# Graph transformer layer with linear attention, edge aggregation and two-expert feed-forward

A Trainium2 kernel in raw Bass, and a series of changes to it. Each change is traced through the code, then its result is given.

The kernel normalizes 49 tiles of 128 rows, splits each value into a high and a low F16 half, and keeps the turned tiles in `xT`; the table of rows also goes to DRAM for the edge gathers. A first loop forms the K product of each tile, splits it in turn, and accumulates the products of tiles and K in four PSUM banks. A second loop over tiles runs the query, the edge aggregation through one-hot matmuls, the projections and a second normalization, and a last loop runs two chosen experts over groups of four tiles and the one tile left over. Most large products are three F16 matmul sums, built by `three`. The five engines run as separate programs and are ordered by named semaphores, many with counts derived from tile and step indices.

## The inputs

The reference program's inputs, by name, type and shape:

~~~text
x: float32 [6250, 512]
src: int32 [100000]
dst: int32 [100000]
L0_gnn_W1: float32 [512, 512]
L0_gnn_b1: float32 [512]
L0_gnn_W2: float32 [512, 512]
L0_gnn_b2: float32 [512]
L0_mix_qkv_weight: float32 [1536, 512]
L0_mix_proj_weight: float32 [512, 512]
L0_mix_proj_bias: float32 [512]
L0_ffn_attn_w: float32 [512, 1]
L0_ffn_attn_b: float32 [1]
L0_ffn_gate_w: float32 [512, 8]
L0_ffn_gate_b: float32 [8]
L0_ffn_w1: float32 [8, 512, 256]
L0_ffn_b1: float32 [8, 256]
L0_ffn_w2: float32 [8, 256, 512]
L0_ffn_b2: float32 [8, 512]
~~~

## The kernel

This version passes the check below. Parts that the changes do not touch are left out, as marked.

~~~python
from contextlib import ExitStack
import numpy as np
import concourse.bass as bass
from concourse import mybir
F32, F16, I32, U32, I16 = mybir.dt.float32, mybir.dt.float16, mybir.dt.int32, mybir.dt.uint32, mybir.dt.int16
ALU = mybir.AluOpType
ACT = mybir.ActivationFunctionType
AX = mybir.AxisListType
P = 128
N, D, E = 6250, 512, 100000
HEAD = 32
NE, H = 8, 256
C = D // P
HC = H // P
T = (N + P - 1) // P
TAIL = N - (T - 1) * P
ROWS = T * P
BLOCKS = (E + P - 1) // P
R = 16
U = 4
NULL = U // 2
COLS = (NULL + BLOCKS + (E % P == 0) + R - 1) // R * R
ROUNDS = COLS // R
RG = R // U
OG = 6
GROUPS = COLS // U
CH = (BLOCKS + P - 1) // P
FULL = BLOCKS // P
XI = 6
NS = 3
SKEW = 0
OFF = 3
LEAD = 6
G4 = 4
NG = T // G4
EPS_LN = 1e-5
EPS_ATT = 1e-15
EPS_GATE = 1e-9
SX = 2.0 ** 10
SW = 2.0 ** 14
SK = 2.0 ** -19
SP_ = 2.0 ** 14
LOW = -1e30
FAR = 32767
K_, Q_, W_, M_, W1_, HB_, W2_, V1_ = range(8)
def real(t):
    return not isinstance(t, int) or 0 <= t < T
def after(eng, sem, count):
    if not isinstance(count, int) or count > 0:
        eng.wait_ge(sem, count)
RAW = (9, 15, 21, 27, 33, 45)
WK, WV, PJ, WQ, G1, G2 = range(6)
EDGES = 37
KP = 28
SLOTS = 4
LAYERS = ((1, T, 0), (T, T + 3, None))
STEPS = {i: [(WV, i + 1)] for i in range(-1, 3)}
# ... lines 58 to 63 left out
ORDER = [s for i in sorted(STEPS) for s in STEPS[i]]
STEPS_ALL = len(ORDER)
def norm_slots(i):
    n = LEAD + (3 * (i + 1) + 1) // 2
    return range(n, min(LEAD + (3 * (i + 2) + 1) // 2, T + 2))
# ... lines 69 to 87 left out
def program(nc, x, src, dst, gw1, gb1, gw2, gb2, qkv_w, proj_w, proj_b, attn_w, attn_b, gate_w, gate_b,
            w1, b1, w2, b2, out):
    ctx = ExitStack()
    with ctx:
        def sb(name, shape, dt):
            return ctx.enter_context(nc.sbuf_tensor(name, shape, dt))
        table = nc.dram_tensor("table", (N, 2 * D), F16, kind="Internal").ap()
        x2_dram = nc.dram_tensor("x2_rows", (ROWS, D), F32, kind="Internal").ap()
        pt_dram = nc.dram_tensor("proj_turned", (P, C * D), F32, kind="Internal").ap()
        xT = sb("xT", [P, T, 2 * C, P], F16)
        flat = xT[:, :, :, :].rearrange("p t a n -> p (t a n)").bitcast(F32)
        def slots(first, n):
            return flat[:, first * D:(first + n) * D]
# ... lines 101 to 125 left out
        hT = ring[:, 2 * G4:4 * G4, :].rearrange("p a f -> p (a f)").rearrange(
            "p (b a e c n) -> p b a e c n", b=2, a=2, e=2, c=HC)
        onehot = sb("onehot", [P, OG * U, P], F16)
        oh32 = onehot[:, :, :].rearrange("p a f -> p (a f)").bitcast(F32)
        plb = oh32[:, 0:C * P].rearrange("p (a f) -> p a f", a=C)
# ... lines 131 to 133 left out
        diag_m, diag_end = work[:, 1, 0:P], work[:, 11, 0:2 * P]
        k32, khl, kacc = work[:, 4], [work[:, 5 + b].bitcast(F16) for b in range(2)], work[:, 7]
        x2, xn2, acc, pT_, x_in, w32, xb, ahT_ = (work[:, k] for k in range(8))
        ah = work[:, 8:12]
        ahT, pT = (v.bitcast(F16).rearrange("p (a c n) -> p a c n", a=2, c=C) for v in (ahT_, pT_))
        pre = work[:, 0:4].rearrange("p (b e) f -> p b e f", b=2)
        act2 = work[:, 4:8].rearrange("p (b e) f -> p b e f", b=2)
# ... lines 141 to 147 left out
        ident = sb("ident", [P, P], F32)
        ident16 = sb("ident16", [P, P], F16)
        ones = sb("ones", [P, P], F32)
        hmask = sb("hmask", [P, P], F16)
        iota_t = sb("iota_t", [P, P], F32)
        zero16 = sb("zero16", [P, P], F16)
        ones16 = sb("ones16", [P, P], F16)
        iota16 = sb("iota16", [P, P], F16)
        tile_base = sb("tile_base", [P, T + 1], F32)
        first_i = sb("first_i", [P, T + 2], I32)
        first_block = sb("first_block", [P, T + 1], I32)
        least = sb("least", [P, 4], F32)
        back16 = sb("back16", [P, 1], F16)
        unsorted = sb("unsorted", [P, 1], F32)
        row0 = sb("row0", [P, 1], F32)
# ... lines 163 to 192 left out
        lsum = sb("lsum", [P, 1], F32)
        wp = sb("wp", [P, 1], F32)
        lw = sb("lw", [P, 1], F32)
        gst = sb("gst", [P, 8], F32)
        abb = sb("abb", [P, 1], F32)
        gwt = sb("gwt", [P, C, NE], F32)
        gbb = sb("gbb", [P, NE], F32)
        pld = sb("pld", [P, 8], F32)
        lg = sb("lg", [P, NE], F32)
        gts = sb("gts", [P, NE], F32)
        top = sb("top", [P, 8], F32)
        topi = sb("topi", [P, 8], U32)
        gexp = sb("gexp", [P, 2], F32)
        b1t = sb("b1t", [P, 2, HC], F32)
        bank = [ctx.enter_context(nc.psum_tensor(f"bank{k}", [P, D], F32)) for k in range(8)]
        ps_t = bank[4][:, :].bitcast(F16).rearrange("p (q n) -> p q n", q=2 * C)
        ps_k = ps_q = bank[5]
        ps_agg, ps_deg = bank[6], bank[7]
        ps_o, ps_b, ps_ta, ps_tp, ps_tx = bank[1], bank[2], bank[3], bank[4], bank[0]
        m_bank = [bank[k] for k in (4, 1, 0, 2)]
        names = """consts ident_made dve_chain pool_chain
            edges_loaded biases_loaded biases_added small_loaded awb_loaded floats_made below_made firsts_made
            wk_turned wk_hi wk_lo diag_made spread scales_made steps_turned steps_act steps_dve pt_stored pt_loaded
            mv_made std_made nmr_made xn_made hi_made lo_made
            t_made t_taken k_made k32_made khi_made klo_made kacc_made g_made
            ksum_made ksb_made gt_hi_copied gt_lo_copied vt_made vtm_made m_made mhi_made matrix_split
            arrived released iota_made oh_made oh_used q_made w_made den_made den2_made rec_made p_made turned_ah turned_p
            turned_x2 agg_made dg_made rd_made ah_made ahT_hi ahT_lo pT_hi pT_lo lin_made xa_made x2_made x2_stored
            st2_made mv2_made std2_made rs2_made xn2_made sraw_made sc_made negm_made exp_made
            m_kept l_made accs_made acc_made x2T_hi x2T_lo xb_made x_loaded2
            best_made wp_made lw_made pooled_made plb_made logits_made lg_made gexp_made chosen
            w1_hi w1_lo w2_hi w2_lo b1_loaded b2_loaded
            z_made g32_made h_hi h_lo eo_made pre_made act_made y_made y_half x2g_loaded out_stored turn pool_turn""".split()
        s = {n: ctx.enter_context(nc.semaphore(n)) for n in names}
        wk_loaded = [ctx.enter_context(nc.semaphore(f"wk_loaded{k}")) for k in range(2)]
        w_loaded = [None] + [ctx.enter_context(nc.semaphore(f"w_loaded{k}")) for k in range(1, 6)]
        e_loaded = [ctx.enter_context(nc.semaphore(f"e_loaded{k}")) for k in range(4)]
        x_loaded = [ctx.enter_context(nc.semaphore(f"xin_loaded{k}")) for k in range(XI)]
        row_stored = [ctx.enter_context(nc.semaphore(f"row_stored{k}")) for k in range(NS)]
        slot_loaded = [ctx.enter_context(nc.semaphore(f"slot_loaded{k}")) for k in range(R)]
        block = ctx.enter_context(nc.Block())
        NCONST = 13
        def natural(t):
            if t < T - NS:
                return xT[:, t + OFF].rearrange("p a n -> p (a n)")
            return (work[:, 10], work[:, 11], awb[:, :])[t - (T - NS)].bitcast(F16)
        def stored(eng, t):
            if t >= 0:
                eng.wait_ge(row_stored[t % NS], 16 * (t // NS) + 16)
        def one(a, k):
            return a[:, bass.ds(k, 1), :].rearrange("p a f -> p (a f)")
        def tile(t):
            return xT[:, bass.ds(t, 1), :, :].rearrange("p t a n -> p (t a) n")
        def half_expert(eng, v, e, h):
            rows = w1[bass.ds(v, 1), h * D // 2:(h + 1) * D // 2, :]
            eng.dma_start(w1raw[:, e, h * C // 2:(h + 1) * C // 2], rows.rearrange("a (c p) h -> p (a c) h", p=P)
                          ).then_inc(e_loaded[e], 16)
        def bcast(v, n):
            return v.rearrange("(a n) -> a n", a=1).to_broadcast([P, n])
        @block.sync
        def _(sp):
            def weight(k, w):
                sp.dma_start(raw_w[k], w.rearrange("(a p) f -> p a f", p=P)).then_inc(w_loaded[k], 16)
# ... lines 256 to 284 left out
            for t in range(XI, T + XI):
                if t < T:
                    n = TAIL if t == T - 1 else P
                    sp.wait_ge(s["xn_made"], t - XI + 1)
                    sp.wait_ge(s["hi_made"], t - XI + 1)
                    sp.dma_start(xin[0:n, t % XI, :], x[t * P:t * P + n, :]).then_inc(x_loaded[t % XI], 16)
                if t == 6:
# ... lines 292 to 307 left out
                n = TAIL if r == T - 1 else P
                sp.wait_ge(s["hi_made"], r + 1)
                sp.wait_ge(s["lo_made"], r + 1)
                stored(sp, r - NS)
                sp.dma_start(table[r * P:r * P + n, :], natural(r)[0:n, :]).then_inc(row_stored[r % NS], 16)
            sp.wait_ge(s["firsts_made"], 1)
            passes = sp.value_load(first_i[0:1, T + 1:T + 2], min_val=1, max_val=T)
# ... lines 315 to 364 left out
        def _(pool):
            made = [0]
            def link(ins):
                made[0] += 1
                ins.then_inc(s["pool_chain"], 1)
                pool.wait_ge(s["pool_chain"], made[0])
# ... lines 371 to 390 left out
            for i in range(KP + 1):
                if i == 16:
# ... lines 393 to 395 left out
                    pool.sem_inc(s["biases_added"], 1)
                pool.wait_ge(s["k32_made"], i + 1)
                pool.wait_ge(s["khi_made"], i + 1)
                pool.tensor_tensor(out=khl[i % 2][:, D:2 * D], in0=k32, in1=khl[i % 2][:, 0:D],
                                   op=ALU.subtract).then_inc(s["klo_made"], 1)
                after(pool, s["kacc_made"], i)
                pool.tensor_tensor(out=kacc, in0=kacc, in1=k32, op=ALU.add).then_inc(s["kacc_made"], 1)
            pool.wait_ge(s["firsts_made"], 1)
            pool.wait_ge(s["steps_act"], ORDER.index(("src", 1)) + 1)
# ... lines 405 to 408 left out
            def fetch(n, ap):
                pool.indirect_dma_start(ring[:, n, :], None, table[:, :],
                                        bass.IndirectOffsetOnAxis(ap=ap, axis=0)).then_inc(slot_loaded[n], 16)
# ... lines 412 to 427 left out
        def _(pe):
            mm = nc.tensor.matmul
            def three(out_, wh, wl, mh, ml, n, first=True, last=True, low=None):
                for c in range(n):
                    mm(out_, wh(c), mh(c), start=first and c == 0, stop=False)
                    mm(out_, wh(c), ml(c), start=False, stop=False)
                if low is not None:
                    pe.wait_ge(*low)
                for c in range(n):
                    r = mm(out_, wl(c), mh(c), start=False, stop=last and c == n - 1)
                return r
            def spread(out_, d):
                return mm(out_, ones[:], d, start=True, stop=True)
            pe.wait_ge(s["diag_made"], 1)
            mm(ps_k[:, 0:1], iota_t[:], row0[:], start=True, stop=True).then_inc(s["spread"], 1)
            pe.wait_ge(s["ident_made"], 1)
            pe.wait_ge(wk_loaded[0], 16)
# ... lines 445 to 449 left out
            pe.wait_ge(s["consts"], 2)
            pe.wait_ge(s["diag_made"], 2)
            spread(ps_k[:, 0:P], diag[:, 0:P]).then_inc(s["spread"], 1)
            def prepare(n, kind, c):
                out_ = bank[6 + n % 2]
                after(pe, s["steps_act"], n - 1)
                after(pe, s["steps_dve"], n - 1)
                if kind == "scale":
                    pe.wait_ge(s["diag_made"], 3)
                    r = spread(out_[:, 0:2 * P], diag)
                elif kind in ("dst", "src"):
                    f = (f_dst, f_src)[kind == "src"]
                    pe.wait_ge(s["floats_made"], 1 + (kind == "src"))
                    for k in range(c * C, min(c * C + C, CH)):
                        r = nc.tensor.transpose(out_[:, k % C * P:(k % C + 1) * P], f[:, k, :], ident[:])
                elif kind == "below":
                    pe.wait_ge(s["consts"], NCONST)
                    pe.wait_ge(s["below_made"], 1)
                    for k in range(CH):
                        mm(out_[:, 0:T + 1], ones16[:], below[:, k, :], start=(k == 0), stop=(k == CH - 1))
                    r = mm(out_[:, T + 1:T + 2], ones16[:], back16[:], start=True, stop=True)
                else:
                    pe.wait_ge(w_loaded[kind], 16)
                    for a in range(C):
                        r = nc.tensor.transpose(out_[:, a * P:(a + 1) * P], raw_w[kind][:, a, c * P:(c + 1) * P], ident[:])
                r.then_inc(s["steps_turned"], 1)
            def group(q, t, part=None, f=None):
# ... lines 477 to 486 left out
                def when(cond, k):
                    with pe.If(cond):
                        add(k)
# ... lines 490 to 510 left out
            def blocks_of(t):
                fa = pe.value_load(first_block[0:1, bass.ds(t, 1)], min_val=0, max_val=COLS * T - 1)
                fb = pe.value_load(first_block[0:1, bass.ds(t + 1, 1)], min_val=0, max_val=COLS * T - 1)
                return fa, fb
# ... lines 515 to 523 left out
                with pe.If(a >= b):
                    mm(agg3, zero16[:], zero16[:, None, :].to_broadcast([P, C, P]), start=True, stop=False, skip_group_check=True)
                    mm(ps_deg[:, 0:1], zero16[:], ones16[:, 0:1], start=True, stop=False, skip_group_check=True)
            def agg_last(t, fb):
                group(fb // U, t, "last", fb % U)
                mm(ps_deg[:, 0:1], zero16[:], ones16[:, 0:1], start=False, stop=True, skip_group_check=True
                   ).then_inc(s["agg_made"], 1)
            def aggregate(t):
                fa, fb = blocks_of(t)
                agg_first(t, fa, fb, 0)
                agg_last(t, fb)
            pe.sem_inc(s["released"], RG)
            pe.sem_inc(s["oh_used"], OG)
            n = 0
            for i in range(-1, T + 1):
                t = i + 1
                if t < T:
                    pe.wait_ge(s["lo_made"], t + 1)
                    after(pe, s["t_taken"], t)
                    for q in range(2 * C):
                        r = nc.tensor.transpose(ps_t[:, q, :], natural(t)[:, q * P:(q + 1) * P], ident16[:])
                    r.then_inc(s["t_made"], 1)
                for kind, c in STEPS.get(i, ()):
                    prepare(n, kind, c)
                    n += 1
                if 0 <= i < T:
                    pe.wait_ge(s["t_taken"], i + 1)
                    after(pe, s["k32_made"], i)
                    after(pe, s["khi_made"], i)
                    if i == 0:
                        pe.wait_ge(s["scales_made"], 1)
                        pe.wait_ge(s["wk_hi"], C)
                        pe.wait_ge(s["wk_lo"], C)
                    three(ps_k[:, :], lambda c: xT[:, i, c, :], lambda c: xT[:, i, C + c, :],
                          lambda c: wk[:, 0, c, :], lambda c: wk[:, 1, c, :], C).then_inc(s["k_made"], 1)
                t = i - 1
                if t >= 0:
                    pe.wait_ge(s["klo_made"], t + 1)
                    kh, kl, xs = khl[t % 2][:, 0:D], khl[t % 2][:, D:2 * D], natural(t)
                    for c in range(C):
                        mm(bank[c][:, :], xs[:, c * P:(c + 1) * P], kh, start=(t == 0), stop=False)
                        mm(bank[c][:, :], xs[:, c * P:(c + 1) * P], kl, start=False, stop=False)
                        r = mm(bank[c][:, :], xs[:, D + c * P:D + (c + 1) * P], kh, start=False, stop=(t == T - 1))
                    r.then_inc(s["g_made"], 1)
            def query(t):
                after(pe, s["w_made"], t)
                three(ps_q[:, :], lambda c: tile(t)[:, c, :], lambda c: tile(t)[:, C + c, :],
                      lambda c: wq[:, 0, c, :], lambda c: wq[:, 1, c, :], C).then_inc(s["q_made"], 1)
            pe.wait_ge(s["kacc_made"], T)
            pe.wait_ge(s["t_taken"], T)
            for c in range(C):
                mm(ps_deg[:, 8 + c:9 + c], kacc[:, c * P:(c + 1) * P], ones[:, 0:1], start=True, stop=True)
            mm(bank[4][:, :], ones[:], kacc, start=True, stop=True).then_inc(s["ksum_made"], 1)
            pe.wait_ge(s["k32_made"], T)
            pe.wait_ge(s["khi_made"], T)
            query(0)
            pe.wait_ge(s["gt_hi_copied"], 2)
            pe.wait_ge(s["gt_lo_copied"], 2)
            for j in range(C):
                for c in range(C):
                    r = mm(bank[0][:, j * P:(j + 1) * P], wvT[:, c, j * P:(j + 1) * P], gt32[:, c, j * P:(j + 1) * P],
                           start=(c == 0), stop=(c == C - 1))
            r.then_inc(s["vt_made"], 1)
            pe.wait_ge(s["vtm_made"], 1)
            pe.wait_ge(s["ksb_made"], 1)
# ... lines 589 to 594 left out
            aggregate(SKEW)
            pe.wait_ge(s["diag_made"], 4)
            spread(bank[3][:, 0:P], diag_m).then_inc(s["spread"], 1)
            def layer(i, skew, k):
# ... lines 599 to 605 left out
                if real(t):
# ... lines 607 to 610 left out
                    for c in range(C):
                        r = nc.tensor.transpose(ps_ta[:, c * P:(c + 1) * P], ah[:, (k - 1) % SLOTS, c * P:(c + 1) * P], ident[:])
                    r.then_inc(s["turned_ah"], 1)
                    after(pe, s["p_made"], t + 1)
# ... lines 615 to 617 left out
                    for c in range(C):
                        r = nc.tensor.transpose(ps_tp[:, c * P:(c + 1) * P], w32[:, c * P:(c + 1) * P], ident[:])
                    r.then_inc(s["turned_p"], 1)
                if ahead is not None:
                    agg_first(ahead, fa, fb, 1)
                t = i - 1
                if real(t):
                    after(pe, s["x2_made"], t)
                    if isinstance(t, int) and t == 0:
                        pe.wait_ge(s["matrix_split"], 2)
                    three(ps_o[:, :], lambda c: tile(t)[:, c, :], lambda c: tile(t)[:, C + c, :],
                          lambda c: wg1[:, 0, c, :], lambda c: wg1[:, 1, c, :], C, last=False)
                if ahead is not None:
                    a, b = fa // U, fb // U
# ... lines 632 to 634 left out
                if real(t):
                    after(pe, s["ahT_lo"], t + 1)
                    three(ps_o[:, :], lambda c: ahT[:, 0, c, :], lambda c: ahT[:, 1, c, :],
                          lambda c: wg2[:, 0, c, :], lambda c: wg2[:, 1, c, :], C, first=False)
                if ahead is not None:
                    agg_last(ahead, fb)
                t = i - 1
                if real(t):
                    after(pe, s["pT_lo"], t + 1)
                    if isinstance(t, int) and t == 0:
                        pe.wait_ge(s["matrix_split"], C)
                    three(ps_b[:, :], lambda c: pT[:, 0, c, :], lambda c: pT[:, 1, c, :],
                          lambda c: wm[:, 0, c, :], lambda c: wm[:, 1, c, :], C).then_inc(s["lin_made"], 1)
                t = i - 2
                if real(t):
                    after(pe, s["xn2_made"], t + 1)
                    after(pe, s["x2T_lo"], t)
                    for c in range(C):
                        r = nc.tensor.transpose(ps_tx[:, c * P:(c + 1) * P], xn2[:, c * P:(c + 1) * P], ident[:])
                    r.then_inc(s["turned_x2"], 1)
            layers(pe, layer)
            def warm(n):
                for _ in range(n):
                    mm(bank[7][:, :].rearrange("p (c n) -> p c n", c=C), zero16[:], zero16[:, None, :].to_broadcast([P, C, P]),
                       start=True, stop=True)
            warm(3)
            pe.wait_ge(s["diag_made"], 5)
            spread(bank[2][:, 0:P], diag_end[:, 0:P]).then_inc(s["spread"], 1)
            warm(4)
# ... lines 664 to 674 left out
            warm(24)
            pe.wait_ge(s["diag_made"], 6)
            spread(bank[2][:, 0:P], diag_end[:, 0:P]).then_inc(s["spread"], 1)
            warm(4)
            pe.wait_ge(s["x2T_lo"], T)
            def hidden(g, tiles):
                for b in range(2 * HC):
                    e, hc = b // HC, b % HC
                    low = None
                    if isinstance(g, int) and g == 0:
                        if b == 1:
                            pe.wait_ge(s["diag_made"], 7)
                            spread(bank[4][:, 0:2 * P], diag_end).then_inc(s["spread"], 1)
                        pe.wait_ge(s["w1_hi"], e + 1)
                        low = (s["w1_lo"], e + 1)
                    after(pe, s["g32_made"], 2 * HC * g - 2 * HC + b + 1)
                    xs = xT[:, bass.ds(g * G4, tiles), :, :]
                    three(bank[b][:, 0:tiles * P].rearrange("p (j n) -> p j n", n=P),
                          lambda c: w1s[:, 0, e, c, hc * P:(hc + 1) * P],
                          lambda c: w1s[:, 1, e, c, hc * P:(hc + 1) * P],
                          lambda c: xs[:, :, c, :], lambda c: xs[:, :, C + c, :], C, low=low).then_inc(s["z_made"], 1)
            def outs(g, tiles):
                if isinstance(g, int) and g == 0:
                    pe.wait_ge(s["w2_lo"], 2)
                after(pe, s["h_lo"], 2 * HC * g + 2 * HC)
                for j in range(tiles):
                    for e in range(2):
                        after(pe, s["pre_made"], 2 * (G4 * g + j) - 4 + e + 1)
                        hh = hT[:, bass.ds(g % 2, 1)].rearrange("p b a e c n -> p (b a) e c n")
                        three(bank[4 + 2 * (j % 2) + e][:, :],
                              lambda c: hh[:, 0, e, c, j * P:(j + 1) * P], lambda c: hh[:, 1, e, c, j * P:(j + 1) * P],
                              lambda c: w2s[:, 0, e, c, :], lambda c: w2s[:, 1, e, c, :], HC).then_inc(s["eo_made"], 1)
            hidden(0, G4)
            pe.wait_ge(s["diag_made"], 8)
            spread(bank[4][:, 0:P], diag_end[:, 0:P]).then_inc(s["spread"], 1)
            hidden(1, G4)
            outs(0, G4)
            with pe.Fori(2, NG) as g:
                hidden(g, G4)
                outs(g - 1, G4)
            hidden(NG, 1)
            outs(NG - 1, G4)
            outs(NG, 1)
        @block.scalar
        def _(act):
            F = nc.scalar.activation
            for t in range(XI):
                act.dma_start(xin[:, t, :], x[t * P:(t + 1) * P, :]).then_inc(x_loaded[t], 16)
            def normalize(n):
                t = n - 1
                if 0 <= t < T:
                    act.wait_ge(s["nmr_made"], t + 1)
                    after(act, s["lo_made"], t - 1)
                    F(xn32[:, t % 2, :], xin[:, t % XI, :], ACT.Identity, bias=nmr[:, t % 2], scale=rstd2[:, t % 2]
                      ).then_inc(s["xn_made"], 1)
                    if RAW[WK] <= t + OFF < RAW[WK] + C:
                        act.wait_ge(s["wk_turned"], C)
                    after(act, s["steps_turned"], raw_read(t))
                    F(natural(t)[:, 0:D], xin[:, t % XI, :], ACT.Identity, bias=nmr[:, t % 2], scale=rstd2[:, t % 2]
                      ).then_inc(s["hi_made"], 1)
                t = n
                if t < T:
                    act.wait_ge(s["mv_made"], t + 1)
                    F(std2[:, t % 2], mv2[:, t % 2, 1:2], ACT.Sqrt, bias=epsc[:], scale=1.0 / (SX * SX)
                      ).then_inc(s["std_made"], 1)
            def prepare(n, kind, c):
                act.wait_ge(s["steps_turned"], n + 1)
                from_ = bank[6 + n % 2]
                if kind in ("scale", "below"):
                    act.wait_ge(s["steps_act"], n)
                    act.sem_inc(s["steps_act"], 1)
                elif kind in ("dst", "src"):
                    col = (dst_col, src_col)[kind == "src"]
                    w = min(C * P, BLOCKS - c * C * P)
                    act.wait_ge(s["consts"], NCONST)
                    F(col[:, NULL + c * C * P:NULL + c * C * P + w], from_[:, 0:w], ACT.Copy).then_inc(s["steps_act"], 1)
                elif kind == WV:
                    F(wvT[:, c, :], from_[:, :], ACT.Copy).then_inc(s["steps_act"], 1)
                elif kind == PJ:
                    F(park[:, c, :], from_[:, :], ACT.Copy).then_inc(s["steps_act"], 1)
                else:
                    w, col = {WQ: (wq, Q_), G1: (wg1, W_), G2: (wg2, W_)}[kind]
                    act.wait_ge(s["scales_made"], 2)
                    F(w[:, 0, c, :], from_[:, :], ACT.Copy, scale=scale[:, col:col + 1]).then_inc(s["steps_act"], 1)
                if (kind, c) == (PJ, C - 1):
                    act.wait_ge(s["steps_act"], n + 1)
                    act.dma_start(pt_dram[:, :], park.rearrange("p a f -> p (a f)")).then_inc(s["pt_stored"], 16)
            def keep_ah(t, k):
                act.wait_ge(s["rd_made"], t + 1)
                after(act, s["turned_ah"], t - SLOTS + 1)
                F(ah[:, k % SLOTS, :], ps_agg[:, :], ACT.Copy, scale=rd[:]).then_inc(s["ah_made"], 1)
            act.wait_ge(s["consts"], 2)
            for n in range(LEAD - 1):
                normalize(n)
            act.wait_ge(s["scales_made"], 1)
            for c in range(C):
                act.wait_ge(s["wk_turned"], c + 1)
                F(wk[:, 0, c, :], bank[c][:, :], ACT.Copy, scale=scale[:, K_:K_ + 1]).then_inc(s["wk_hi"], 1)
            normalize(LEAD - 1)
            done = 0
            for i in range(-1, T):
                t = i + 1
                if t < T:
                    act.wait_ge(s["t_made"], t + 1)
                    after(act, s["g_made"], t - OFF + 1)
                    stored(act, t - OFF)
                    F(xT[:, t, :, :], ps_t, ACT.Copy).then_inc(s["t_taken"], 1)
                for n in norm_slots(i):
                    normalize(n)
                for kind, c in STEPS.get(i, ()):
                    prepare(done, kind, c)
                    done += 1
                if i == 14:
                    act.wait_ge(s["edges_loaded"], 144)
                    F(f_dst, raw_dst, ACT.Copy).then_inc(s["floats_made"], 1)
                    F(f_src, raw_src, ACT.Copy).then_inc(s["floats_made"], 1)
                if i >= 0:
                    act.wait_ge(s["k_made"], i + 1)
                    after(act, s["klo_made"], i)
                    after(act, s["kacc_made"], i)
                    F(k32, ps_k[:, :], ACT.Relu, scale=SK).then_inc(s["k32_made"], 1)
                    after(act, s["g_made"], i - 1)
                    F(khl[i % 2][:, 0:D], ps_k[:, :], ACT.Relu, scale=SK).then_inc(s["khi_made"], 1)
            act.wait_ge(s["pt_stored"], 16)
            act.dma_start(pT32.rearrange("p a f -> p (a f)"), pt_dram[:, :]).then_inc(s["pt_loaded"], 16)
            act.wait_ge(s["g_made"], T)
            act.wait_ge(s["klo_made"], T)
            act.wait_ge(s["kacc_made"], T)
            for c in range(2):
                F(gt32[:, c, :], bank[c][:, :], ACT.Copy).then_inc(s["gt_hi_copied"], 1)
            stored(act, T - 1)
            act.dma_start(awb[:], attn_w.rearrange("(a n) b -> a (n b)", a=1).to_broadcast([P, D])
                          ).then_inc(s["awb_loaded"], 16)
            act.wait_ge(s["vt_made"], 1)
            act.dma_start(x_in, x[0:P, :]).then_inc(s["x_loaded2"], 16)
            act.wait_ge(s["scales_made"], 3)
            for j in range(C):
                F(wm[:, 0, j, :], m_bank[j][:, :], ACT.Copy, scale=kscale[:, j:j + 1]).then_inc(s["mhi_made"], 1)
            keep_ah(SKEW, SKEW)
            def layer(i, skew, k):
                t = i - 3
                if real(t):
                    after(act, s["turned_x2"], t + 1)
                    F(tile(t)[:, 0:C, :], ps_tx[:, :].rearrange("p (c n) -> p c n", c=C), ACT.Copy).then_inc(s["x2T_hi"], 1)
                t = i - 2
                if real(t):
# ... lines 821 to 824 left out
                if real(t):
                    after(act, s["turned_ah"], t + 1)
                    F(ahT[:, 0], ps_ta[:, :].rearrange("p (c n) -> p c n", c=C), ACT.Copy).then_inc(s["ahT_hi"], 1)
                    after(act, s["turned_p"], t + 1)
                    F(pT[:, 0], ps_tp[:, :].rearrange("p (c n) -> p c n", c=C), ACT.Copy, scale=SP_).then_inc(s["pT_hi"], 1)
                t = i - 2
                if real(t):
# ... lines 832 to 834 left out
                    after(act, s["acc_made"], t)
                    F(acc, acc, ACT.Copy, scale=e2[:, 0:1]).then_inc(s["accs_made"], 1)
                    after(act, s["x2_stored"], 16 * t)
                    after(act, s["x2_made"], t + 1)
# ... lines 839 to 856 left out
            for e, col in enumerate((W1_, V1_)):
                act.wait_ge(s["scales_made"], 4 + e)
                F(w1s[:, 0, e], w1raw[:, e], ACT.Copy, scale=scale[:, col:col + 1]).then_inc(s["w1_hi"], 1)
            def hidden(g, n):
                for b in range(2 * HC):
                    e, hc = b // HC, b % HC
                    after(act, s["z_made"], 2 * HC * g + b + 1)
                    after(act, s["h_lo"], 2 * HC * g - 2 * HC + b + 1)
                    F(g32[b][:, 0:n], bank[b][:, 0:n], ACT.Gelu, bias=b1t[:, e, hc:hc + 1], scale=mix[:, 3 + 2 * e:4 + 2 * e]
                      ).then_inc(s["g32_made"], 1)
                    after(act, s["g32_made"], 2 * HC * g + b + 1)
                    if isinstance(g, int) and g == 0 and b == 0:
                        act.wait_ge(s["scales_made"], 6)
                    after(act, s["eo_made"], 2 * G4 * g - 2 * G4)
                    hh = hT[:, bass.ds(g % 2, 1)].rearrange("p b a e c n -> p (b a) e c n")
                    F(hh[:, 0, e, hc, 0:n], g32[b][:, 0:n], ACT.Copy, scale=scale[:, HB_:HB_ + 1]).then_inc(s["h_hi"], 1)
            def outs(g, tiles):
                for j in range(tiles):
                    for e in range(2):
                        m = 2 * (G4 * g + j) + e
                        after(act, s["pre_made"], m + 1)
                        after(act, s["y_half"], m - 3)
                        F(act2[:, j % 2, e], pre[:, j % 2, e], ACT.Gelu).then_inc(s["act_made"], 1)
            hidden(0, G4 * P)
            act.wait_ge(s["scales_made"], 7)
            for e in range(2):
                F(w2s[:, 0, e], w2raw[:, e], ACT.Copy, scale=scale[:, W2_:W2_ + 1]).then_inc(s["w2_hi"], 1)
            hidden(1, G4 * P)
            outs(0, G4)
# ... lines 886 to 892 left out
        def _(dve):
            V = nc.vector
            made = [0]
            def link(ins):
                made[0] += 1
                ins.then_inc(s["dve_chain"], 1)
                dve.wait_ge(s["dve_chain"], made[0])
# ... lines 900 to 906 left out
            def largest(raw, col):
                link(V.tensor_reduce(amax[:, col:col + 1], raw, AX.XY, ALU.max, apply_absolute_value=True))
            def on_diagonal(d, cols):
                for k, col in enumerate(cols):
                    link(V.tensor_scalar(d[:, k * P:(k + 1) * P], ident[:], amax[:, col:col + 1], None, ALU.mult))
            def spread_max(a, b, from_):
                link(V.tensor_reduce(gmax[:, a:b], from_.rearrange("p (k n) -> p k n", n=P), AX.X, ALU.max))
            def normalize(n):
                t = n - 1
                if 0 <= t < T:
                    dve.wait_ge(s["std_made"], t + 1)
                    link(V.reciprocal(rs0[:], std2[:, t % 2]))
                    m = rowmask[:] if t == T - 1 else ones[:, 0:1]
                    link(V.tensor_scalar(rstd2[:, t % 2], rs0[:], m, None, ALU.mult))
                    V.tensor_scalar(nmr[:, t % 2], mv2[:, t % 2, 0:1], rstd2[:, t % 2], -1.0, ALU.mult, ALU.mult
                                    ).then_inc(s["nmr_made"], 1)
                t = n - 2
                if 0 <= t < T:
                    dve.wait_ge(s["xn_made"], t + 1)
                    dve.wait_ge(s["hi_made"], t + 1)
                    V.tensor_tensor(natural(t)[:, D:2 * D], xn32[:, t % 2, :], natural(t)[:, 0:D],
                                    ALU.subtract).then_inc(s["lo_made"], 1)
                t = n
                if t < T:
                    dve.wait_ge(x_loaded[t % XI], 16 * (t // XI) + 16)
                    link(V.bn_stats(st6[:], xin[:, t % XI, :]))
                    V.bn_aggr(mv2[:, t % 2], st6[:]).then_inc(s["mv_made"], 1)
            def prepare(n, kind, c):
                dve.wait_ge(s["steps_turned"], n + 1)
                from_ = bank[6 + n % 2]
                if kind == "scale":
                    spread_max(Q_, W_ + 1, from_[:, 0:2 * P])
                    dve.wait_ge(s["steps_dve"], n)
                    dve.sem_inc(s["steps_dve"], 1)
                    powers(Q_, W_ + 1)
                    dve.sem_inc(s["scales_made"], 1)
                elif kind == "below":
                    link(V.tensor_copy(firsts, from_[:, 0:T + 1]))
                    link(V.tensor_scalar(firsts, firsts, float(NULL), None, ALU.add))
                    link(V.tensor_scalar(unsorted[:], from_[:, T + 1:T + 2], 0.0, None, ALU.is_gt))
                    dve.wait_ge(s["steps_dve"], n)
                    dve.sem_inc(s["steps_dve"], 1)
                    link(V.tensor_scalar(uns, uns, float(COLS * T - 1), None, ALU.min))
                    link(V.tensor_tensor(uns, uns, firsts, ALU.subtract))
                    link(V.scalar_tensor_tensor(out=first_block[:], in0=uns, scalar=unsorted[:], in1=firsts,
                                                op0=ALU.mult, op1=ALU.add))
                    link(V.tensor_scalar(first_i[:, 0:T + 1], first_block[:], U.bit_length() - 1, None,
                                         ALU.arith_shift_right))
                    link(V.tensor_scalar(first_i[:, T + 1:T + 2], unsorted[:], float(T - 1), 1.0, ALU.mult, ALU.add))
                    dve.sem_inc(s["firsts_made"], 1)
                elif kind in (WQ, G1, G2):
                    w, col = {WQ: (wq, Q_), G1: (wg1, W_), G2: (wg2, W_)}[kind]
                    dve.wait_ge(s["steps_act"], n + 1)
                    V.scalar_tensor_tensor(out=w[:, 1, c, :], in0=from_[:, :], scalar=scale[:, col:col + 1],
                                           in1=w[:, 0, c, :], op0=ALU.mult, op1=ALU.subtract).then_inc(s["steps_dve"], 1)
                else:
                    after(dve, s["steps_dve"], n)
                    dve.sem_inc(s["steps_dve"], 1)
# ... lines 965 to 987 left out
            def degrees(t):
# ... lines 989 to 992 left out
                V.reciprocal(rd[:], dg[:]).then_inc(s["rd_made"], 1)
            V.memset(row0[:], 0.0).then_inc(s["turn"], 1)
            link(V.memset(iota_t[:, 0:1], 0.0))
            link(V.memset(row0[0:1, :], 1.0))
# ... lines 997 to 1031 left out
            for i in range(-1, T):
# ... lines 1033 to 1047 left out
                if i > KP:
                    dve.wait_ge(s["k32_made"], i + 1)
                    dve.wait_ge(s["khi_made"], i + 1)
                    V.tensor_tensor(khl[i % 2][:, D:2 * D], k32, khl[i % 2][:, 0:D], ALU.subtract
                                    ).then_inc(s["klo_made"], 1)
                    dve.wait_ge(s["kacc_made"], i)
                    V.tensor_tensor(kacc, kacc, k32, ALU.add).then_inc(s["kacc_made"], 1)
            dve.wait_ge(s["g_made"], T)
            V.tensor_copy(gt32[:, 2, :], bank[2][:, :]).then_inc(s["gt_lo_copied"], 1)
            dve.wait_ge(s["ksum_made"], 1)
# ... lines 1058 to 1216 left out
            def expert_max(raw, k, rearrange, to, landed):
                dve.wait_ge(e_loaded[k], landed)
                link(V.tensor_reduce(to, raw.rearrange(rearrange), AX.X, ALU.max, apply_absolute_value=True))
# ... lines 1220 to 1230 left out
            def down(col):
                link(V.tensor_scalar(undo[:, col:col + 1], pow2[:, col:col + 1], 1.0 / SW, None, ALU.mult))
# ... lines 1233 to 1271 left out
            def hidden(g, n):
                for b in range(2 * HC):
                    e, hc = b // HC, b % HC
                    after(dve, s["h_hi"], 2 * HC * g + b + 1)
                    hh = hT[:, bass.ds(g % 2, 1)].rearrange("p b a e c n -> p (b a) e c n")
                    V.scalar_tensor_tensor(out=hh[:, 1, e, hc, 0:n], in0=g32[b][:, 0:n], scalar=scale[:, HB_:HB_ + 1],
                                           in1=hh[:, 0, e, hc, 0:n], op0=ALU.mult, op1=ALU.subtract
                                           ).then_inc(s["h_lo"], 1)
            def outs(g, tiles, hold=False, held=None):
                def add(j):
                    y = x2g[:, bass.ds(g % 2, 1), j, :].rearrange("p a f -> p (a f)")
                    if j == 0:
                        after(dve, s["x2g_loaded"], 16 * g + 16)
                    for e in range(2):
                        m = 2 * (G4 * g + j) + e
                        after(dve, s["act_made"], m + 1)
                        after(dve, s["y_half"], m)
                        r = V.scalar_tensor_tensor(out=y, in0=act2[:, j % 2, e], scalar=gexp[:, e:e + 1], in1=y,
                                                   op0=ALU.mult, op1=ALU.add)
                        r.then_inc(s["y_half"], 1)
                    after(dve, s["y_half"], m + 1)
                    dve.sem_inc(s["y_made"], 1)
                for j in range(tiles):
                    for e in range(2):
                        m = 2 * (G4 * g + j) + e
                        after(dve, s["eo_made"], m + 1)
                        after(dve, s["act_made"], m - 3)
                        V.scalar_tensor_tensor(out=pre[:, j % 2, e], in0=bank[4 + 2 * (j % 2) + e][:, :],
                                               scalar=mix[:, 4:5], in1=b2b[:, e], op0=ALU.mult, op1=ALU.add
                                               ).then_inc(s["pre_made"], 1)
                    if held and j == 0:
                        held()
                    if j:
                        add(j - 1)
                if hold:
                    return lambda: add(tiles - 1)
                add(tiles - 1)
# ... lines 1309 to 1323 left out
_INS = ['x', 'src', 'dst', 'L0_gnn_W1', 'L0_gnn_b1', 'L0_gnn_W2', 'L0_gnn_b2', 'L0_mix_qkv_weight',
        'L0_mix_proj_weight', 'L0_mix_proj_bias', 'L0_ffn_attn_w', 'L0_ffn_attn_b', 'L0_ffn_gate_w',
        'L0_ffn_gate_b', 'L0_ffn_w1', 'L0_ffn_b1', 'L0_ffn_w2', 'L0_ffn_b2']
def kernel(**inputs):
# ... lines 1328 to 1331 left out
    for name in _INS:
        a = np.ascontiguousarray(inputs[name])
        arrays[f"in_{name}"] = a
        args.append(nc.dram_tensor(f"in_{name}", a.shape, mybir.dt.from_np(a.dtype), kind="ExternalInput").ap())
    args.append(nc.dram_tensor("out_x", (N, D), F32, kind="ExternalOutput").ap())
# ... lines 1337 to 1340 left out
~~~

## The check

Each version is built for the chip and then run in the instruction-level simulator with its race detector on. The run must end, and the outputs must be finite and agree with the reference within bounds. A version can fail by a data race (a PSUM bank conflict among them), a semaphore race, a deadlock, NaN or inf, wrong values, a read of memory that it has not written, or a refusal by the build. The simulator fills memory that was never written with NaN and refuses most reads of bytes that still belong to an earlier tile.

## Change 1, to the kernel above

~~~diff
--- before.py
+++ after.py
@@ -205,10 +205,10 @@
         gexp = sb("gexp", [P, 2], F32)
         b1t = sb("b1t", [P, 2, HC], F32)
         bank = [ctx.enter_context(nc.psum_tensor(f"bank{k}", [P, D], F32)) for k in range(8)]
-        ps_t = bank[4][:, :].bitcast(F16).rearrange("p (q n) -> p q n", q=2 * C)
         ps_k = ps_q = bank[5]
         ps_agg, ps_deg = bank[6], bank[7]
         ps_o, ps_b, ps_ta, ps_tp, ps_tx = bank[1], bank[2], bank[3], bank[4], bank[0]
+        k_bank = lambda i: bank[5 - i % 2]
         m_bank = [bank[k] for k in (4, 1, 0, 2)]
         names = """consts ident_made dve_chain pool_chain
             edges_loaded biases_loaded biases_added small_loaded awb_loaded floats_made below_made firsts_made
@@ -230,6 +230,7 @@
         x_loaded = [ctx.enter_context(nc.semaphore(f"xin_loaded{k}")) for k in range(XI)]
         row_stored = [ctx.enter_context(nc.semaphore(f"row_stored{k}")) for k in range(NS)]
         slot_loaded = [ctx.enter_context(nc.semaphore(f"slot_loaded{k}")) for k in range(R)]
+        turned = [ctx.enter_context(nc.semaphore(f"tile_turned{k}")) for k in range(2)]
         block = ctx.enter_context(nc.Block())
         NCONST = 13
         def natural(t):
@@ -536,25 +537,18 @@
             pe.sem_inc(s["oh_used"], OG)
             n = 0
             for i in range(-1, T + 1):
-                t = i + 1
-                if t < T:
-                    pe.wait_ge(s["lo_made"], t + 1)
-                    after(pe, s["t_taken"], t)
-                    for q in range(2 * C):
-                        r = nc.tensor.transpose(ps_t[:, q, :], natural(t)[:, q * P:(q + 1) * P], ident16[:])
-                    r.then_inc(s["t_made"], 1)
                 for kind, c in STEPS.get(i, ()):
                     prepare(n, kind, c)
                     n += 1
                 if 0 <= i < T:
-                    pe.wait_ge(s["t_taken"], i + 1)
-                    after(pe, s["k32_made"], i)
-                    after(pe, s["khi_made"], i)
+                    pe.wait_ge(turned[i % 2], 16 * (i // 2) + 16)
+                    after(pe, s["k32_made"], i - 1)
+                    after(pe, s["khi_made"], i - 1)
                     if i == 0:
                         pe.wait_ge(s["scales_made"], 1)
                         pe.wait_ge(s["wk_hi"], C)
                         pe.wait_ge(s["wk_lo"], C)
-                    three(ps_k[:, :], lambda c: xT[:, i, c, :], lambda c: xT[:, i, C + c, :],
+                    three(k_bank(i)[:, :], lambda c: xT[:, i, c, :], lambda c: xT[:, i, C + c, :],
                           lambda c: wk[:, 0, c, :], lambda c: wk[:, 1, c, :], C).then_inc(s["k_made"], 1)
                 t = i - 1
                 if t >= 0:
@@ -570,7 +564,7 @@
                 three(ps_q[:, :], lambda c: tile(t)[:, c, :], lambda c: tile(t)[:, C + c, :],
                       lambda c: wq[:, 0, c, :], lambda c: wq[:, 1, c, :], C).then_inc(s["q_made"], 1)
             pe.wait_ge(s["kacc_made"], T)
-            pe.wait_ge(s["t_taken"], T)
+            pe.wait_ge(s["khi_made"], T - 1)
             for c in range(C):
                 mm(ps_deg[:, 8 + c:9 + c], kacc[:, c * P:(c + 1) * P], ones[:, 0:1], start=True, stop=True)
             mm(bank[4][:, :], ones[:], kacc, start=True, stop=True).then_inc(s["ksum_made"], 1)
@@ -737,6 +731,13 @@
                     act.wait_ge(s["mv_made"], t + 1)
                     F(std2[:, t % 2], mv2[:, t % 2, 1:2], ACT.Sqrt, bias=epsc[:], scale=1.0 / (SX * SX)
                       ).then_inc(s["std_made"], 1)
+            def turn(t):
+                if t < T:
+                    act.wait_ge(s["hi_made"], t + 1)
+                    act.wait_ge(s["lo_made"], t + 1)
+                    after(act, s["g_made"], t - OFF + 1)
+                    stored(act, t - OFF)
+                    act.dma_start_transpose(xT[:, t, :, :], natural(t)).then_inc(turned[t % 2], 16)
             def prepare(n, kind, c):
                 act.wait_ge(s["steps_turned"], n + 1)
                 from_ = bank[6 + n % 2]
@@ -773,12 +774,9 @@
             normalize(LEAD - 1)
             done = 0
             for i in range(-1, T):
-                t = i + 1
-                if t < T:
-                    act.wait_ge(s["t_made"], t + 1)
-                    after(act, s["g_made"], t - OFF + 1)
-                    stored(act, t - OFF)
-                    F(xT[:, t, :, :], ps_t, ACT.Copy).then_inc(s["t_taken"], 1)
+                if i < 0:
+                    turn(0)
+                    turn(1)
                 for n in norm_slots(i):
                     normalize(n)
                 for kind, c in STEPS.get(i, ()):
@@ -792,9 +790,10 @@
                     act.wait_ge(s["k_made"], i + 1)
                     after(act, s["klo_made"], i)
                     after(act, s["kacc_made"], i)
-                    F(k32, ps_k[:, :], ACT.Relu, scale=SK).then_inc(s["k32_made"], 1)
+                    F(k32, k_bank(i)[:, :], ACT.Relu, scale=SK).then_inc(s["k32_made"], 1)
                     after(act, s["g_made"], i - 1)
-                    F(khl[i % 2][:, 0:D], ps_k[:, :], ACT.Relu, scale=SK).then_inc(s["khi_made"], 1)
+                    F(khl[i % 2][:, 0:D], k_bank(i)[:, :], ACT.Relu, scale=SK).then_inc(s["khi_made"], 1)
+                    turn(i + 2)
             act.wait_ge(s["pt_stored"], 16)
             act.dma_start(pT32.rearrange("p a f -> p (a f)"), pt_dram[:, :]).then_inc(s["pt_loaded"], 16)
             act.wait_ge(s["g_made"], T)
~~~

The change replaces the TensorEngine transposes and Scalar copies that filled `xT` with DMA transposes counted on the two `turned` semaphores, and alternates the K product between `bank[5]` and `bank[4]`. Two things are to be checked: whether each `turned` wait proves that its own tile has landed in `xT`, and whether every read of a bank through `k_bank` ends before that bank is written again.

`turn(0)` and `turn(1)` are issued first, one on each `turned` semaphore, and `turn(i + 2)` comes after `act.wait_ge(s["k_made"], i + 1)` on the same sequencer. The matmuls behind that count start only after `pe.wait_ge(turned[i % 2], 16 * (i // 2) + 16)`. Tile `i` has therefore given all its 16 increments before tile `i + 2` adds any to the same semaphore. One transfer is in flight per semaphore, and by the Trainium skill's DMA page the full 16 means that all data landed. Slot `t` held `natural(t - 3)`, whose matmuls and row store `turn(t)` awaits.

`k_bank` gives `bank[5]` to even tiles and `bank[4]` to odd ones. Ahead of tile `i` the PE waits for `k32_made` and `khi_made` at `i - 1`, which count both reads of tile `i - 2`, the bank's previous user. After the loop, tile 47 is the last in `bank[4]`, and `khi_made` at 48 precedes the `ksum_made` matmul. Tile 48 is in `bank[5]`, and `query(0)` follows both counts at 49.

Verdict: it passes the check.

Result: the version passed the check.

## Change 2, to the kernel above

~~~diff
--- before.py
+++ after.py
@@ -570,7 +570,7 @@
                 three(ps_q[:, :], lambda c: tile(t)[:, c, :], lambda c: tile(t)[:, C + c, :],
                       lambda c: wq[:, 0, c, :], lambda c: wq[:, 1, c, :], C).then_inc(s["q_made"], 1)
             pe.wait_ge(s["kacc_made"], T)
-            pe.wait_ge(s["t_taken"], T)
+            pe.wait_ge(s["khi_made"], T - 1)
             for c in range(C):
                 mm(ps_deg[:, 8 + c:9 + c], kacc[:, c * P:(c + 1) * P], ones[:, 0:1], start=True, stop=True)
             mm(bank[4][:, :], ones[:], kacc, start=True, stop=True).then_inc(s["ksum_made"], 1)
~~~

The change replaces the wait on `t_taken` at `T`, ahead of the column-sum matmuls, with a wait on `khi_made` at `T - 1`. Two things are to be checked: whether the last copy out of `ps_t` is finished before the `ksum_made` matmul writes `bank[4]`, and whether every tile of `xT` that `query(0)` reads is written by then.

The last transposes into `ps_t` are those of tile 48, issued at `i` = 47; the Scalar copy of that tile raises `t_taken` to 49. At `i` = 48 the PE passes `pe.wait_ge(s["t_taken"], i + 1)`, which asks for 49, before its K product. The wait that was taken out asked for the same 49 later on the same sequencer. For `i` = 48 and 49 the test `t < T` fails, so nothing is put into `ps_t` again, and `bank[4]` is free for the `ksum_made` matmul. The new count, `khi_made` at 48, was also awaited at `i` = 48.

`query(0)` reads `tile(0)`, which is `xT[:, 0]` alone. Its copy is `t_taken` at 1, awaited at `i` = 0, and `natural(t)` starts at slot 3, so it does not overwrite slot 0. The product goes to `bank[5]`, and the waits for `k32_made` and `khi_made` at `T` still stand ahead of it. `kacc` is complete by `kacc_made` at 49, which is also kept.

Verdict: it passes the check.

Result: the version passed the check.

## Change 3, on top of change 1

~~~diff
--- before.py
+++ after.py
@@ -214,7 +214,7 @@
             edges_loaded biases_loaded biases_added small_loaded awb_loaded floats_made below_made firsts_made
             wk_turned wk_hi wk_lo diag_made spread scales_made steps_turned steps_act steps_dve pt_stored pt_loaded
             mv_made std_made nmr_made xn_made hi_made lo_made
-            t_made t_taken k_made k32_made khi_made klo_made kacc_made g_made
+            t_turned k_made k32_made khi_made klo_made kacc_made g_made
             ksum_made ksb_made gt_hi_copied gt_lo_copied vt_made vtm_made m_made mhi_made matrix_split
             arrived released iota_made oh_made oh_used q_made w_made den_made den2_made rec_made p_made turned_ah turned_p
             turned_x2 agg_made dg_made rd_made ah_made ahT_hi ahT_lo pT_hi pT_lo lin_made xa_made x2_made x2_stored
@@ -541,7 +541,7 @@
                     prepare(n, kind, c)
                     n += 1
                 if 0 <= i < T:
-                    pe.wait_ge(turned[i % 2], 16 * (i // 2) + 16)
+                    pe.wait_ge(s["t_turned"], 16 * i + 16)
                     after(pe, s["k32_made"], i - 1)
                     after(pe, s["khi_made"], i - 1)
                     if i == 0:
@@ -737,7 +737,7 @@
                     act.wait_ge(s["lo_made"], t + 1)
                     after(act, s["g_made"], t - OFF + 1)
                     stored(act, t - OFF)
-                    act.dma_start_transpose(xT[:, t, :, :], natural(t)).then_inc(turned[t % 2], 16)
+                    act.dma_start_transpose(xT[:, t, :, :], natural(t)).then_inc(s["t_turned"], 16)
             def prepare(n, kind, c):
                 act.wait_ge(s["steps_turned"], n + 1)
                 from_ = bank[6 + n % 2]
~~~

The change counts all the DMA transposes issued by `turn` on one semaphore, `t_turned`, in place of the two `turned` semaphores chosen by tile parity. Two things are to be checked: whether `t_turned` at `16 * i + 16` proves that tile `i` of `xT` has fully landed, and whether no remaining code needs `t_made`, `t_taken` or an increment of `turned`.

ScalarE's sequencer issues `turn(0)` and then `turn(1)` at `i` = -1, and both now end in `.then_inc(s["t_turned"], 16)`. Between them stand only waits for `hi_made` and `lo_made` at 2, and `normalize(5)` had already waited for `lo_made` at 3 after earlier calls raised `hi_made`; the `g_made` and `stored` waits are skipped for negative tiles. No line makes the second transfer wait for the first, so 32 increments are pending on one semaphore.

The PE's first wait on `t_turned` is for 16. The Trainium skill's DMA page says that the engines of one transfer finish independently, each adding 1, and that two transfers in flight on one semaphore can fill each other's count. Eight increments from each transfer reach 16 while part of tile 0 may still be missing, so the wait does not name its transfer: a semaphore race, harmful on a chip too.

As to the other names, no printed line uses `t_made` or `t_taken`, and both uses of `turned` moved together. The fault is the shared count.

Verdict: it fails with a semaphore race.

Result: the version failed with a semaphore race.

~~~text
SemaphoreRace: PE (I-3442) waits for semaphore $129 t_turned >= 16, which can be met by Activation (I-11310) (incremented it to 16) and also by Activation (I-11313) (incremented it to 32): on hardware the wait may pass after either.
~~~
